# A change to a kernel

A Trainium2 kernel in raw Bass. Each change is traced through the code before it is run; then its result is given, and at the end why.

## The inputs

From the reference program:

~~~python
kernel_name = 'mk_cond_resid_d2_seqx_r2_c74ad0'
~~~

The reference program's inputs, by name, type and shape:

~~~text
x: float32 [16, 512, 512]
itok_B_0_8: int32 [16]
itok_B_0_7: int32 [16]
L0_cond_W1: float32 [10, 512, 128]
L0_cond_b1: float32 [10, 128]
L0_cond_W2: float32 [10, 128, 512]
L0_cond_b2: float32 [10, 512]
L0_cond_gamma: float32 [10, 512]
L0_cond_beta: float32 [10, 512]
L1_cond_W1: float32 [512, 2048]
L1_cond_b1: float32 [2048]
L1_cond_W2: float32 [2048, 384]
L1_cond_b2: float32 [384]
L1_cond_We: float32 [8, 2048, 128]
L1_cond_be: float32 [8, 128]
~~~

## The kernel

This version passes the check below. Parts that the changes do not touch are left out, as marked.

~~~python
import numpy as np
import concourse.bass as bass
from concourse import mybir
P = 128
class Pair:
    def __init__(self, index):
        self.index = index
    def batch(self, b):
# ... lines 9 to 14 stand in the diff
    ALU, ACT = mybir.AluOpType, mybir.ActivationFunctionType
    EPS = 1e-5
    BATCHES, TOK, D = x.shape
    HID = m_b1.shape[0] * m_b1.shape[1]
    SHARED, PART = m_w2.shape[1], m_we.shape[-1]
    LANGS, EXPERTS = a_w1.shape[0], m_we.shape[0]
    PAIRS = BATCHES // 2
    KC = D // P
    TT = TOK // P
    HC = HID // P
# ... lines 25 to 27 left out
    B11, B21, B22, T4, T1, T2, T3 = range(7)
    C11, C12, C22, C21 = range(4)
    place = [384]
    def sb(name, shape, dt=f32, over=None):
        size = 4
        for n in shape[1:]:
            size *= n
        at = place[0] if over is None else homes[over]
        if over is None:
            place[0] += (size + 31) // 32 * 32
        homes[name] = at
        return nc.alloc_sbuf_tensor_at(name, shape, dt, offset=at)
    homes = {}
    HI, LO = 0, 1
# ... lines 42 to 48 left out
    g_raw = sb("g_raw", [P, 2, 2, 2, 2, TOK], f32, "g")
    xTs = sb("xTs", [P, 2, 2, TOK], f32r)
    xTs_raw = sb("xTs_raw", [P, 2, 2, TOK], f32, "xTs")
    aw = sb("aw", [P, 2, 2, D], f32r)
    aw_raw = sb("aw_raw", [P, 2, 2, D], f32, "aw")
    h0 = sb("h0", [P, 2, TOK], f32r)
    h0_raw = sb("h0_raw", [P, 2, TOK], f32, "h0")
    b12 = sb("b12", [P, 2, TOK])
    t1 = sb("t1", [P, 2, TOK])
    s1, u2, q = (sb(n, [P, TOK]) for n in ("s1", "u2", "q"))
    x1 = sb("x1", [P, 2, TT, D])
    resid = sb("resid", [P, 2, TT, D])
    xs = sb("xs", [P, TT, D])
    vecs = sb("vecs", [P, 3, D])
    m_bias = sb("m_bias", [P, 2, D])
    a21 = sb("a21", [P, 2, 2 * P])
    ident = sb("ident", [P, P])
    m_b1_sb = sb("m_b1_sb", [P, HC])
    mean_var = sb("mean_var", [P, 2, TT, 2])
    var_eps = sb("var_eps", [P, 2 * TT])
    rstd = sb("rstd", [P, 2 * TT])
    stats = sb("stats", [P, 6])
# ... lines 71 to 76 stand in the diff
    up_a, up_b, up_c = (nc.alloc_psum_tensor(f"up_{n}", [P, TOK], f32) for n in "abc")
    down = [nc.alloc_psum_tensor(f"down{t}", [P, D], f32) for t in range(TT)]
    aux = nc.alloc_psum_tensor("aux", [P, TOK], f32)
    def sem(name):
        return nc.alloc_semaphore(name)
    def sems(name, n):
        return [sem(f"{name}{j}") for j in range(n)]
    in_w1, in_w2, in_w1raw = sems("in_w1_", 2), sems("in_w2_", 2), sems("in_w1raw_", 2)
    kept_w1, kept_w2 = sems("kept_w1_", 2), sems("kept_w2_", 2)
    in_e = [sems(f"in_e{b}_", 2) for b in range(2)]
    in_xT = [sems(f"in_xT{b}_", KC) for b in range(2)]
    in_x = [sems(f"in_x{b}_", TT) for b in range(2)]
    in_aw = [sems(f"in_aw{b}_", 2) for b in range(2)]
    in_b1, in_vec, in_gamma, in_mb = (sems(n, 2) for n in ("in_b1_", "in_vec", "in_gamma", "in_mb"))
    in_const = sem("in_const")
    out_done = [sems(f"out_done{b}_", TT) for b in range(2)]
    pe_p = [None, *sems("pe_p", 8)[1:]]
    pe_h, pe_y = sems("pe_h", 2), sems("pe_y", 2)
    pe_a1, pe_a2 = sem("pe_a1"), sem("pe_a2")
    pe_tr = sems("pe_tr", 2)
    act_s1, act_gelu, act_ghi = sem("act_s1"), sem("act_gelu"), sem("act_ghi")
    act_xhi, act_h0, act_h0hi = sem("act_xhi"), sem("act_h0"), sem("act_h0hi")
    act_b12, act_bhi, act_thi = sem("act_b12"), sem("act_bhi"), sem("act_thi")
    act_w1hi, act_w2hi = sem("act_w1hi"), sem("act_w2hi")
    dve_q, dve_u2, dve_c12, dve_c22, dve_c21 = (sem(n) for n in ("dve_q", "dve_u2", "dve_c12", "dve_c22", "dve_c21"))
    dve_glo, dve_xlo, dve_h0lo, dve_blo, dve_t = (sem(n) for n in ("dve_glo", "dve_xlo", "dve_h0lo", "dve_blo", "dve_t"))
    dve_u, dve_st, dve_mv, dve_var, dve_gm, dve_x1 = (
        sem(n) for n in ("dve_u", "dve_st", "dve_mv", "dve_var", "dve_gm", "dve_x1"))
    dve_out = sems("dve_out", 2)
# ... lines 106 to 111 stand in the diff
    def raw(ap):
        return ap.bitcast(f32)
    def xT_tile(m, b, k):
        return (g[:, b, k % 2, k // 2], g_raw[:, b, k % 2, k // 2]) if m is first else (xTs[:, k % 2], xTs_raw[:, k % 2])
    def aw_tile(m, b, n):
        return (xTs[:, n], xTs_raw[:, n]) if m is first and b == 1 else (aw[:, n], aw_raw[:, n])
    def h0_tile(m, b):
# ... lines 119 to 124 stand in the diff
        return resid[:, 1, n, :] if m is first and b == 1 else vecs[:, n, :]
    B2, GAMMA, BETA = range(3)
    def before(i):
        return pairs[i.index - 1]
    def group_done(eng, pr, b, k):
        if k % 2 == 0:
            eng.wait_ge(pe_h[b], pr.count(GROUPS // 2, k // 2 + 1))
        else:
            eng.wait_ge(pe_y[b], pr.count(2 * GROUPS, TT * (k // 2 + 1)))
    def slots_free(eng, i, b, k):
        if k >= 2:
            group_done(eng, i, b, k - 2)
        elif i is not first:
            group_done(eng, before(i), b, k - 2 + GROUPS)
# ... lines 139 to 144 stand in the diff
        return eng.matmul(bank, a_lo, b_hi, start=False, stop=closes, skip_group_check=True)
    def product(eng, bank, k, of_w, of_x, opens, closes):
        for c in range(2):
            s = slice(c * P, (c + 1) * P)
            last = three_passes(eng, bank[:, :], w1[:, k % 2, HI, of_w, s], w1[:, k % 2, LO, of_w, s],
                                bo[:, of_x, c, HI, :], bo[:, of_x, c, LO, :],
                                opens and c == 0, closes and c == 1)
        return last
    def pe_p1(eng, i, m, k):
        if i is first:
            eng.wait_ge(dve_w1, k + 1)
        else:
            eng.wait_ge(in_w1[k % 2], i.count(8 * GROUPS, 16 * (k // 2 + 1) - 8 * GROUPS))
        if k == 0:
            eng.wait_ge(dve_blo, i.count(6, 2))
            if i is not first:
                eng.wait_ge(act_b12, i.count(2, 2))
        if i is not first or k > 0:
# ... lines 163 to 169 stand in the diff
            eng.wait_ge(pool_tlo, i.count(8, 2))
            eng.wait_ge(dve_blo, i.count(6, 3))
            eng.wait_ge(dve_t, i.count(8, 4))
        if i is not first or k > 0:
# ... lines 174 to 180 stand in the diff
            eng.wait_ge(pool_tlo, i.count(8, TLO_ORDER.index((T2, 1)) + 1))
            eng.wait_ge(dve_blo, i.count(6, 5))
            eng.wait_ge(dve_t, i.count(8, 7))
        if m and k == GROUPS - 1:
            eng.wait_ge(act_b12, m.count(2, 1))
        if i is not first or k > 0:
            eng.wait_ge(dve_c21, i.count(GROUPS, k))
        product(eng, up_b, k, S2, T2, True, False).then_inc(pe_p[6], 1)
    def pe_p2(eng, i, k):
        if k == 0:
            eng.wait_ge(dve_blo, i.count(6, 6))
        eng.wait_ge(act_s1, i.count(GROUPS, k + 1))
        product(eng, up_a, k, A12, B21, False, True).then_inc(pe_p[2], 1)
    def pe_p3(eng, i, k):
        eng.wait_ge(dve_q, i.count(GROUPS, k + 1))
        product(eng, up_c, k, S4, B22, False, True).then_inc(pe_p[3], 1)
    def pe_p7(eng, i, k):
        eng.wait_ge(dve_u2, i.count(GROUPS, k + 1))
        product(eng, up_b, k, S3, T3, False, False).then_inc(pe_p[7], 1)
    def pe_p4(eng, i, k):
# ... lines 201 to 203 left out
        product(eng, up_b, k, A22, T4, False, True).then_inc(pe_p[4], 1)
    def pe_down(eng, pr, b, k):
# ... lines 206 to 212 left out
        cols = slice(b * PART, b * PART + D)
        for h in range(2):
            tile = (C11, C21)[h] if b == 0 else (C12, C22)[h]
            eng.wait_ge(dve_glo, pr.count(4 * GROUPS, 4 * k + tile + 1))
            for t in range(TT):
                if opens and h == 0:
                    if b == 1:
                        eng.wait_ge(dve_out[0], pr.count(4 * GROUPS, 2 * TT * (k // 2) + 2 * (t + 1)))
                    elif pr is not first or k > 0:
                        eng.wait_ge(dve_out[1], pr.count(2 * GROUPS, TT * (k // 2 - 1) + t + 1))
                s = slice(t * P, (t + 1) * P)
                last = three_passes(eng, down[t][:, :], g[:, b, k % 2, h, HI, s], g[:, b, k % 2, h, LO, s],
                                    w2[:, k % 2, h, HI, cols], w2[:, k % 2, h, LO, cols],
                                    opens and h == 0, closes and h == 1)
                if closes and h == 1:
                    last.then_inc(pe_y[b], 1)
        if opens:
# ... lines 230 to 257 stand in the diff
        last.then_inc(pe_tr[b], 1)
    def pe_step(eng, i, m, k):
        if i is not first or k > 0:
            pe_p1(eng, i, m, k)
        pe_p5(eng, i, m, k)
        if k == 0:
            if i is not first:
                eng.wait_ge(dve_c21, i.count(GROUPS, 0))
            pe_transpose(eng, i, 0, 2, up_b)
            eng.wait_ge(dve_blo, i.count(6, 4))
            eng.wait_ge(dve_t, i.count(8, 6))
            pe_transpose(eng, i, 0, 3)
        if m and k == GROUPS - 1:
            eng.wait_ge(dve_x1, m.count(2 * TT, 2 * TT))
            eng.wait_ge(dve_c21, i.count(GROUPS, k))
            pe_transpose(eng, m, 1, 0, up_b)
            eng.wait_ge(act_h0, m.count(2, 2))
            pe_transpose(eng, m, 0, 0)
# ... lines 276 to 318 left out
        if m and k == GROUPS - 1:
            eng.wait_ge(dve_blo, m.count(6, 2))
            eng.wait_ge(dve_t, m.count(8, 2))
            pe_transpose(eng, m, 1, 3)
    def act_first_sum(eng, i, k):
# ... lines 324 to 326 left out
        eng.copy(s1[:, :], up_a[:, :]).then_inc(act_s1, 1)
    def act_g(eng, i, k, tile):
# ... lines 329 to 338 left out
        values = g_raw[:, b, k % 2, h, LO, :]
        source = (up_a[:, :], u2[:, :], q[:, :], values)[tile]
        j = k + h * GROUPS
        eng.activation(values, source, ACT.Gelu, bias=m_b1_sb[:, j:j + 1]).then_inc(act_gelu, 1)
        eng.wait_ge(act_gelu, i.count(4 * GROUPS, 4 * k + tile + 1))
        eng.copy(g[:, b, k % 2, h, HI, :], values).then_inc(act_ghi, 1)
    def act_xT_hi(eng, m, b, k):
        tile, values = xT_tile(m, b, k)
        eng.wait_ge(in_xT[b][k], m.count(16, 16))
        eng.copy(tile[:, HI, :], values[:, LO, :]).then_inc(act_xhi, 1)
    def act_relu(eng, m, b, bank=aux):
        tile, values = h0_tile(m, b)
        eng.wait_ge(pe_a1, m.count(2 * KC, (b + 1) * KC))
        eng.wait_ge(in_b1[b], m.count(16, 16))
        if m is not first:
            eng.wait_ge(pe_a2, m.count(2 * TT, b * TT))
            if b == 0:
# ... lines 356 to 361 stand in the diff
        tile, values = aw_tile(m, b, n)
        eng.wait_ge(in_aw[b][n], m.count(16, 16))
        eng.copy(tile[:, HI, :], values[:, LO, :]).then_inc(aw_rounded, 1)
    def act_b12_copy(eng, m, c, bank=aux):
        eng.wait_ge(pe_tr[1], m.count(KC, c + 1))
        eng.copy(b12[:, c, :], bank[:, :]).then_inc(act_b12, 1)
    def act_b11_hi(eng, m, c, bank=aux):
        eng.wait_ge(pe_tr[0], m.count(KC, c + 1))
        eng.wait_ge(pe_p[1], m.count(GROUPS, 0))
        eng.copy(bo[:, B11, c, HI, :], bank[:, :]).then_inc(act_bhi, 1)
    def act_b22_hi(eng, m, c, bank=aux):
        eng.wait_ge(pe_tr[1], m.count(KC, 2 + c + 1))
        eng.wait_ge(pe_p[3], m.count(GROUPS, 0))
        eng.copy(bo[:, B22, c, HI, :], bank[:, :]).then_inc(act_bhi, 1)
    def act_b21_hi(eng, m, c, bank=aux):
        eng.wait_ge(pe_tr[0], m.count(KC, 2 + c + 1))
        eng.wait_ge(pe_p[2], m.count(GROUPS, 0))
        eng.copy(bo[:, B21, c, HI, :], bank[:, :]).then_inc(act_bhi, 1)
# ... lines 380 to 384 left out
    def act_t_hi(eng, m, of, c):
        eng.wait_ge(dve_t, m.count(8, T_ORDER.index((of, c)) + 1))
        eng.wait_ge(pe_p[T_PRODUCT[of]], m.count(GROUPS, 0))
        eng.copy(bo[:, of, c, HI, :], t_values(of, c)).then_inc(act_thi, 1)
    def act_w1_hi(eng, k):
        eng.wait_ge(pool_s, 4 * (k + 1))
        eng.copy(w1[:, k % 2, HI, :, :], w1_raw[:, k % 2, LO, :, :]).then_inc(act_w1hi, 1)
    def act_w2_hi(eng, k):
        eng.wait_ge(in_w2[k % 2], 16 * (k // 2 + 1))
        eng.copy(w2[:, k % 2, :, HI, PART:D], w2_raw[:, k % 2, :, LO, PART:D]).then_inc(act_w2hi, 1)
# ... lines 395 to 452 left out
    def dve_sum_u2(eng, i, k):
# ... lines 454 to 456 left out
        eng.tensor_tensor(u2[:, :], up_b[:, :], s1[:, :], ALU.add).then_inc(dve_u2, 1)
    def dve_sum_c12(eng, i, k):
        eng.wait_ge(pe_p[3], i.count(GROUPS, k + 1))
        eng.wait_ge(dve_u2, i.count(GROUPS, k + 1))
        eng.tensor_tensor(u2[:, :], up_c[:, :], u2[:, :], ALU.add).then_inc(dve_c12, 1)
    def dve_sum_c22(eng, i, k):
        eng.wait_ge(pe_p[7], i.count(GROUPS, k + 1))
        eng.wait_ge(dve_q, i.count(GROUPS, k + 1))
        eng.tensor_tensor(q[:, :], up_b[:, :], q[:, :], ALU.add).then_inc(dve_c22, 1)
    def dve_sum_c21(eng, i, k):
        eng.wait_ge(pe_p[4], i.count(GROUPS, k + 1))
        slots_free(eng, i, 0, k)
        eng.tensor_tensor(g_raw[:, 0, k % 2, 1, LO, :], up_b[:, :], s1[:, :], ALU.add).then_inc(dve_c21, 1)
    def dve_g_lo(eng, i, k, tile):
        b, h = ((0, 0), (1, 0), (1, 1), (0, 1))[tile]
        eng.wait_ge(act_ghi, i.count(4 * GROUPS, 4 * k + tile + 1))
        eng.tensor_tensor(g[:, b, k % 2, h, LO, :], g_raw[:, b, k % 2, h, LO, :],
                          raw(g[:, b, k % 2, h, HI, :]), ALU.subtract).then_inc(dve_glo, 1)
    def dve_down_sum(eng, pr, b, k):
        for t in range(TT):
            eng.wait_ge(pe_y[b], pr.count(2 * GROUPS, TT * (k // 2) + t + 1))
            if k == 1:
                eng.wait_ge(pool_res, pr.count(2 * TT, b * TT + t + 1))
            if b == 0:
                if k > 1:
                    eng.wait_ge(dve_out[0], pr.count(4 * GROUPS, 2 * TT * (k // 2 - 1) + 2 * (t + 1)))
                eng.tensor_tensor(resid[:, 0, t, SHARED:D], down[t][:, 0:PART], resid[:, 0, t, SHARED:D],
                                  ALU.add).then_inc(dve_out[0], 1)
                eng.tensor_tensor(resid[:, 0, t, 0:SHARED], down[t][:, PART:D], resid[:, 0, t, 0:SHARED],
                                  ALU.add).then_inc(dve_out[0], 1)
            else:
                if k > 1:
                    eng.wait_ge(dve_out[1], pr.count(2 * GROUPS, TT * (k // 2 - 1) + t + 1))
                eng.tensor_tensor(resid[:, 1, t, :], down[t][:, :], resid[:, 1, t, :],
# ... lines 491 to 514 stand in the diff
        eng.bn_aggr(mean_var[:, b, t, :], stats[:, :]).then_inc(dve_mv, 1)
        eng.wait_ge(dve_mv, m.count(2 * TT, n))
        eng.tensor_scalar(var_eps[:, n - 1:n], mean_var[:, b, t, 1:2], EPS, None, ALU.add).then_inc(dve_var, 1)
        if t == 0:
# ... lines 519 to 524 stand in the diff
        eng.wait_ge(dve_gm, m.count(2 * TT, n))
        eng.scalar_tensor_tensor(out=x1[:, b, t, :], in0=x1[:, b, t, :], scalar=rstd[:, n - 1:n],
                                 in1=xs_tile(m, b, t), op0=ALU.mult, op1=ALU.add).then_inc(dve_x1, 1)
    def dve_b_lo(eng, m, of, c, bank=aux):
        eng.wait_ge(act_bhi, m.count(6, (B11, B22, B21).index(of) * 2 + c + 1))
        eng.tensor_tensor(bo[:, of, c, LO, :], bank[:, :], raw(bo[:, of, c, HI, :]),
                          ALU.subtract).then_inc(dve_blo, 1)
    def dve_t1(eng, m, c, bank=aux):
        eng.wait_ge(act_b12, m.count(2, c + 1))
        eng.wait_ge(pool_tlo, m.count(8, 0))
        eng.tensor_tensor(t1[:, c, :], b12[:, c, :], bank[:, :], ALU.subtract).then_inc(dve_t, 1)
    def dve_t3_t2(eng, m, c, bank=aux):
        eng.wait_ge(act_bhi, m.count(6, 2 + c + 1))
        eng.wait_ge(pe_p[7], m.count(GROUPS, 0))
        eng.tensor_tensor(bo_raw[:, T3, c, LO, :], bank[:, :], b12[:, c, :], ALU.subtract).then_inc(dve_t, 1)
        eng.wait_ge(pe_a2, m.count(2 * TT, 2 * TT))
        eng.wait_ge(dve_t, m.count(8, c + 1))
        eng.tensor_tensor(t2_raw(c), bank[:, :], t1[:, c, :], ALU.subtract).then_inc(dve_t, 1)
    def dve_t4(eng, m, c, bank=aux):
        eng.wait_ge(act_bhi, m.count(6, 4 + c + 1))
        eng.wait_ge(pe_p[4], m.count(GROUPS, 0))
        eng.wait_ge(dve_t, m.count(8, T_ORDER.index((T2, c)) + 1))
        eng.tensor_tensor(bo_raw[:, T4, c, LO, :], bank[:, :], t2_raw(c), ALU.subtract).then_inc(dve_t, 1)
    def dve_w1_lo(eng, k):
        eng.wait_ge(act_w1hi, k + 1)
        eng.tensor_tensor(w1[:, k % 2, LO, :, :], w1_raw[:, k % 2, LO, :, :], raw(w1[:, k % 2, HI, :, :]),
                          ALU.subtract).then_inc(dve_w1, 1)
    def dve_w2_lo(eng, k):
        eng.wait_ge(act_w2hi, k + 1)
        eng.tensor_tensor(w2[:, k % 2, :, LO, PART:D], w2_raw[:, k % 2, :, LO, PART:D],
                          raw(w2[:, k % 2, :, HI, PART:D]), ALU.subtract).then_inc(dve_w2, 1)
    def dve_step(eng, i, m, k):
# ... lines 557 to 608 left out
        if m and k in ADAPTER_DOWN:
            b, t = ADAPTER_DOWN[k]
            dve_add_adapter(eng, m, b, t, up_a)
            dve_add_adapter(eng, m, b, t + 1, up_c)
        if i is first and k < GROUPS - 1:
            dve_w1_lo(eng, k + 1)
        if m and k in ADAPTER_DOWN:
            b, t = ADAPTER_DOWN[k]
            dve_moments(eng, m, b, t)
            dve_moments(eng, m, b, t + 1)
        if i is first and k == 0:
            dve_w2_lo(eng, 0)
        if m and k == GROUPS - 1:
            dve_b_lo(eng, m, B11, 1)
            dve_t1(eng, m, 1)
            dve_t3_t2(eng, m, 0, up_c)
            dve_b_lo(eng, m, B22, 0, up_c)
        dve_g_lo(eng, i, k, C12)
        dve_g_lo(eng, i, k, C22)
        if i is first and k % 2 == 1 and k > 1:
# ... lines 629 to 647 stand in the diff
        eng.tensor_tensor(rstd[:, n - 1:n], var_eps[:, n - 1:n], minus_half[:, :], ALU.pow).then_inc(pool_rstd, 1)
    def pool_residual(eng, i, b, t):
        eng.wait_ge(dve_x1, i.count(2 * TT, 2 * TT))
        eng.wait_ge(in_mb[b], i.count(16, 32))
        if i is not first:
            eng.wait_ge(out_done[b][t], i.count(16, 0))
        eng.tensor_tensor(resid[:, b, t, :], x1[:, b, t, :], m_bias[:, b, :], ALU.add).then_inc(pool_res, 1)
    def pool_expert(eng, i, b, k):
        cols = slice(0, PART) if b == 0 else slice(D, WIDE)
        hi, values = w2[:, k % 2, :, HI, cols], w2_raw[:, k % 2, :, LO, cols]
        eng.wait_ge(in_e[b][k % 2], i.count(8 * GROUPS, 16 * (k // 2 + 1)))
        eng.tensor_tensor(hi, values, ones[:, :, :].to_broadcast([P, 2, PART]), ALU.mult).then_inc(pool_eh[b], 1)
        eng.wait_ge(pool_eh[b], i.count(GROUPS, k + 1))
        eng.tensor_tensor(w2[:, k % 2, :, LO, cols], values, raw(hi), ALU.subtract).then_inc(pool_e[b], 1)
    def pool_t_lo(eng, m, of, c):
        eng.wait_ge(act_thi, m.count(8, T_ORDER.index((of, c)) + 1))
        eng.tensor_tensor(bo[:, of, c, LO, :], t_values(of, c), raw(bo[:, of, c, HI, :]),
                          ALU.subtract).then_inc(pool_tlo, 1)
    def pool_weight_sums(eng, k):
        w = w1_raw[:, k % 2, LO]
        eng.wait_ge(in_w1raw[k % 2], 48 * (k // 2 + 1))
        eng.tensor_tensor(w[:, S1, :], a21[:, k % 2, :], w[:, A22, :], ALU.add).then_inc(pool_s, 1)
        eng.tensor_tensor(w[:, S3, :], w[:, A11, :], a21[:, k % 2, :], ALU.subtract).then_inc(pool_s, 1)
        eng.wait_ge(pool_s, 4 * k + 1)
        eng.tensor_tensor(w[:, S2, :], w[:, S1, :], w[:, A11, :], ALU.subtract).then_inc(pool_s, 1)
        eng.wait_ge(pool_s, 4 * k + 3)
        eng.tensor_tensor(w[:, S4, :], w[:, A12, :], w[:, S2, :], ALU.subtract).then_inc(pool_s, 1)
# ... lines 675 to 718 left out
    def load_xT(eng, m, b, k):
        if m is not first:
            eng.wait_ge(pe_a1, m.count(2 * KC, b * KC + k // 2 * 2))
        eng.dma_start(xT_tile(m, b, k)[1][:, LO, :], xT[m.batch(b), k, :, :]).then_inc(in_xT[b][k], 16)
    def load_aw(eng, m, b, n, language):
        if m is not first:
            if n == 0:
                eng.wait_ge(pe_a1, m.count(2 * KC, b * KC))
            else:
                eng.wait_ge(pe_a2, m.count(2 * TT, b * TT))
        src = a_w1 if n == 0 else a_w2
        eng.dma_start(aw_tile(m, b, n)[1][:, LO, :], src[language, :, :]).then_inc(in_aw[b][n], 16)
    def load_b1(eng, m, b, language):
        if m is not first:
# ... lines 733 to 740 stand in the diff
        if m is not first:
            eng.wait_ge(dve_gm, m.count(2 * TT, b * TT))
        eng.dma_start(vec_tile(m, b, GAMMA), a_gamma[language, :, :].to_broadcast([P, D])).then_inc(in_gamma[b], 16)
    def load_x(eng, m, b, ts=range(TT)):
        for t in ts:
            if m is not first:
                eng.wait_ge(dve_x1, m.count(2 * TT, (b - 1) * TT + t + 1))
            eng.dma_start(xs_tile(m, b, t), x[m.batch(b), t * P:(t + 1) * P, :]).then_inc(in_x[b][t], 16)
    def load_expert_bias(eng, m, b, expert_id):
        eng.wait_ge(pool_res, m.count(2 * TT, 0))
# ... lines 751 to 753 left out
    def load_w1_raw(eng, k):
# ... lines 755 to 757 left out
        w = w1_raw[:, k % 2, LO]
# ... lines 759 to 761 left out
    def keep_w1(eng, k):
        eng.wait_ge(dve_w1, k + 1)
        eng.dma_start(raw(w1_kept[k, :, :, :, :]), raw(w1[:, k % 2, :, :, :])).then_inc(kept_w1[k % 2], 16)
    def load_w1(eng, i, k):
        eng.wait_ge(kept_w1[k % 2], 8 * GROUPS)
        eng.wait_ge(pe_p[4], i.count(GROUPS, k - 1))
        eng.dma_start(raw(w1[:, k % 2, :, :, :]), raw(w1_kept[k, :, :, :, :])).then_inc(in_w1[k % 2], 16)
    def load_w2_raw(eng, k):
# ... lines 770 to 773 left out
        eng.dma_start(w2_raw[:, k % 2, :, LO, PART:D], m_w2_groups[k, :, :, :]).then_inc(in_w2[k % 2], 16)
# ... lines 775 to 794 left out
    def language_of(eng, m, b):
        return eng.value_load(lang[0:1, m.batch(b):m.batch(b) + 1], min_val=0, max_val=LANGS - 1)
# ... lines 797 to 802 left out
    def sp_pair(eng, i, m, after, ids):
# ... lines 804 to 808 left out
        for k in range(GROUPS):
# ... lines 810 to 853 left out
            if m and k == 1:
                load_xT_pair(eng, m, 1, 0)
                load_aw(eng, m, 1, 0, language_b)
# ... lines 857 to 867 left out
    def load_xT_pair(eng, m, b, k):
        if m:
            load_xT(eng, m, b, k)
            load_xT(eng, m, b, k + 1)
    def run(eng, step):
        for n, i in enumerate(pairs):
            for k in range(GROUPS):
                step(eng, i, pairs[n + 1] if n + 1 < PAIRS else None, k)
# ... lines 876 to 901 stand in the diff
            experts = expert_ids(eng, first)
            load_experts(eng, 0, experts)
            for b in range(2):
                eng.dma_start(m_bias[:, b, 0:SHARED], m_b2.to_broadcast([P, SHARED])).then_inc(in_mb[b], 16)
                load_expert_bias(eng, first, b, experts[b])
# ... lines 907 to 909 left out
            ids = experts, language_of(eng, pairs[1], 0)
            for n, i in enumerate(pairs):
                ids = sp_pair(eng, i, pairs[n + 1] if n + 1 < PAIRS else None,
                              pairs[n + 2] if n + 2 < PAIRS else None, ids)
            for b in range(2):
                store(eng, last_pair, b)
            for b in range(2):
                for t in range(TT):
# ... lines 918 to 1007 stand in the diff
            dve_sum_c21(eng, last_pair, GROUPS - 1)
            dve_g_lo(eng, last_pair, GROUPS - 1, C21)
            dve_down_sum(eng, last_pair, 0, GROUPS - 1)
            dve_down_sum(eng, last_pair, 1, GROUPS - 1)
        @block.gpsimd
        def _(eng):
# ... lines 1014 to 1038 stand in the diff
           L1_cond_We, L1_cond_be):
    import concourse.bacc as bacc
    from concourse.bass_utils import run_bass_kernel_spmd
    B, S, D = x.shape
    L, _, A = L0_cond_W1.shape
    HID = L1_cond_W1.shape[1]
    E, _, PART = L1_cond_We.shape
    KC, HC = D // P, HID // P
    c = np.ascontiguousarray
    arrays = {
        "xT": c(np.asarray(x).transpose(0, 2, 1).reshape(B, KC, P, S)),
# ... lines 1050 to 1052 left out
        "a_w1": c(np.asarray(L0_cond_W1).reshape(L, KC, P, A).transpose(0, 2, 1, 3).reshape(L, P, KC * A)),
# ... lines 1054 to 1071 left out
~~~

## The check

Each version is built for the chip and then run in the instruction-level simulator with its race detector on. The run must end, and the outputs must be finite and agree with the reference within bounds. A version can fail by a data race, a semaphore race, a deadlock, NaN or inf, wrong values, a read of memory that it has not written, or a refusal by the build. The simulator fills memory that was never written with NaN and refuses most reads of bytes that still belong to an earlier tile. The race detector takes semaphore waits and drains, with what follows from them, as order. Queue order serves between TensorE's matmuls and transposes, except in the row-tile case below; on another engine it does not order a compute instruction's write after an earlier compute instruction's read, whatever the distance. It also counts as data races, when nothing orders them, two engines on one PSUM bank and 32-partition quadrant, reads included; two matmuls from different row tiles of one tiling mode into one bank and quadrant; and two Pool instructions in which different Q7 cores both read or both write the same 16 partitions, the cores being counted from each operand's start partition. A wait on an engine's compute instruction covers its earlier compute instructions. Most reads of SBUF or PSUM bytes last written under another tensor's name are refused, padding included.

## Change 1, to the kernel above

~~~diff
--- before.py
+++ after.py
@@ -9,6 +9,8 @@
         return self.index * 2 + b
     def count(self, per_pair, extra):
         return self.index * per_pair + extra
+    def front(self, per_pair, extra):
+        return (self.index - 1) * per_pair + extra
 def build(nc, xT, x, lang, expert, a_w1, a_b1, a_w2, a_b2, a_gamma, a_beta,
           m_w1, m_b1, m_w2, m_b2, m_we, m_be, out):
     f32, f32r = mybir.dt.float32, mybir.dt.float32r
@@ -71,6 +73,7 @@
     a_b1_sb = sb("a_b1_sb", [P, 2])
     spare = sb("spare", [P, 1])
     ones = sb("ones", [P, 1, 1])
+    ones_row = sb("ones_row", [P, P])
     minus_half = sb("minus_half", [P, 1])
     w1_kept = nc.dram_tensor("w1_kept", [GROUPS, P, 2, 7, 2 * P], f32r, kind="Internal").ap()
     w2_kept = nc.dram_tensor("w2_kept", [GROUPS, P, 2, 2, SHARED], f32r, kind="Internal").ap()
@@ -106,6 +109,7 @@
     dve_w1, dve_w2 = sem("dve_w1"), sem("dve_w2")
     pool_c, pool_ident, aw_rounded, aw_split = sem("pool_c"), sem("pool_ident"), sem("aw_rounded"), sem("aw_split")
     pool_xb, pool_rstd, pool_res, pool_tlo = sem("pool_xb"), sem("pool_rstd"), sem("pool_res"), sem("pool_tlo")
+    pool_first_xb, pool_first_beta = sem("pool_first_xb"), sem("pool_first_beta")
     pool_eh, pool_e, pool_s = sems("pool_eh", 2), sems("pool_e", 2), sem("pool_s")
     pairs = [Pair(n) for n in range(PAIRS)]
     first, last_pair = pairs[0], pairs[-1]
@@ -119,6 +123,8 @@
         return (bo[:, T4, 1], bo_raw[:, T4, 1]) if m is first and b == 1 else (h0[:, :], h0_raw[:, :])
     def t2_raw(c):
         return h0_raw[:, c, :]
+    def x_b2_tile(t):
+        return g_raw[:, 0, t % 2, t // 2, HI, :]
     def xs_tile(m, b, t):
         return resid[:, 0, t, :] if m is first and b == 1 else xs[:, t, :]
     def vec_tile(m, b, n):
@@ -139,6 +145,8 @@
     ADAPTER_UP = {0: (0, 0), 1: (0, 2), 2: (1, 0), 3: (1, 2)}
     ADAPTER_DOWN = {2: (0, 0), 3: (0, 2), 4: (1, 0), 5: (1, 2)}
     ADAPTER_WEIGHTS = {0: (0, 0), 1: (0, 1), 2: (1, 0), 4: (1, 1)}
+    FIRST_BANKS = down, (up_b, down[0], down[3], aux)
+    WARMING = 20
     def three_passes(eng, bank, a_hi, a_lo, b_hi, b_lo, opens, closes):
         eng.matmul(bank, a_hi, b_hi, start=opens, stop=False, skip_group_check=True)
         eng.matmul(bank, a_hi, b_lo, start=False, stop=False, skip_group_check=True)
@@ -163,7 +171,7 @@
             eng.wait_ge(act_gelu, i.count(4 * GROUPS, 4 * (k - 1) + C11 + 1))
         if m and k - 1 in ADAPTER_DOWN:
             b, t = ADAPTER_DOWN[k - 1]
-            eng.wait_ge(dve_u, m.count(2 * TT, b * TT + t + 1))
+            eng.wait_ge(dve_u, m.front(2 * TT, b * TT + t + 1))
         product(eng, up_a, k, A11, B11, True, False).then_inc(pe_p[1], 1)
     def pe_p5(eng, i, m, k):
         if k == 0:
@@ -174,7 +182,7 @@
             eng.wait_ge(dve_c12, i.count(GROUPS, k))
         if m and k - 1 in ADAPTER_DOWN:
             b, t = ADAPTER_DOWN[k - 1]
-            eng.wait_ge(dve_u, m.count(2 * TT, b * TT + t + 2))
+            eng.wait_ge(dve_u, m.front(2 * TT, b * TT + t + 2))
         product(eng, up_c, k, S1, T1, True, False).then_inc(pe_p[5], 1)
     def pe_p6(eng, i, m, k):
         if k == 0:
@@ -230,28 +238,51 @@
             last.then_inc(pe_h[b], 1)
     def pe_adapter_up(eng, m, b, k, bank=aux):
         if k == 0:
-            eng.wait_ge(aw_split, m.count(4, 2 * b + 1))
-            if m is not first:
-                if b == 0:
-                    eng.wait_ge(dve_blo, m.count(6, 0))
-                    eng.wait_ge(dve_t, m.count(8, 0))
-                else:
-                    eng.wait_ge(act_h0, m.count(2, 1))
-        eng.wait_ge(dve_xlo, m.count(2 * KC, b * KC + k + 1))
+            eng.wait_ge(aw_split, m.front(4, 2 * b + 1))
+            if b == 0:
+                eng.wait_ge(dve_blo, m.count(6, 0))
+                eng.wait_ge(dve_t, m.count(8, 0))
+            else:
+                eng.wait_ge(act_h0, m.count(2, 1))
+        eng.wait_ge(dve_xlo, m.front(2 * KC, b * KC + k + 1))
         tile, wt = xT_tile(m, b, k)[0], aw_tile(m, b, 0)[0]
         s = slice(k * P, (k + 1) * P)
         three_passes(eng, bank[:, :], wt[:, HI, s], wt[:, LO, s], tile[:, HI, :], tile[:, LO, :],
                      k == 0, k == KC - 1).then_inc(pe_a1, 1)
     def pe_adapter_down(eng, m, b, t, bank):
         if t == 0:
-            eng.wait_ge(aw_split, m.count(4, 2 * b + 2))
-            eng.wait_ge(dve_h0lo, m.count(2, b + 1))
-        if m is first and b == 1:
-            eng.wait_ge(dve_u, t + 1)
+            eng.wait_ge(aw_split, m.front(4, 2 * b + 2))
+            eng.wait_ge(dve_h0lo, m.front(2, b + 1))
         h, wt = h0_tile(m, b)[0], aw_tile(m, b, 1)[0]
         s = slice(t * P, (t + 1) * P)
         three_passes(eng, bank[:, :], h[:, HI, s], h[:, LO, s], wt[:, HI, :], wt[:, LO, :],
                      True, True).then_inc(pe_a2, 1)
+    def pe_first_up(eng, b, bank):
+        eng.wait_ge(in_aw[b][0], 16)
+        wt = aw_tile(first, b, 0)[1]
+        for k in range(KC):
+            eng.wait_ge(in_xT[b][k], 16)
+            eng.matmul(bank[:, :], wt[:, LO, k * P:(k + 1) * P], xT_tile(first, b, k)[1][:, LO, :],
+                       start=k == 0, stop=k == KC - 1, skip_group_check=True).then_inc(pe_a1, 1)
+    def pe_first_tile(eng, b, t, bank):
+        s = slice(t * P, (t + 1) * P)
+        if b == 0:
+            eng.wait_ge(pool_first_xb, t + 1)
+            eng.matmul(bank[:, :], ident[:, :], x_b2_tile(t), start=True, stop=False, skip_group_check=True)
+        else:
+            eng.wait_ge(in_x[1][t], 16)
+            if t > 0:
+                eng.wait_ge(dve_x1, 1 if t == 1 else TT)
+            eng.matmul(bank[:, :], ident[:, :], xs_tile(first, 1, t), start=True, stop=False, skip_group_check=True)
+            if t == 0:
+                eng.wait_ge(in_vec[1], 32)
+            eng.matmul(bank[:, :], ones_row[0:1, :], vec_tile(first, 1, B2)[0:1, :], start=False, stop=False,
+                       skip_group_check=True)
+        if t == 0:
+            eng.wait_ge(act_h0, b + 1)
+            eng.wait_ge(in_aw[b][1], 16)
+        eng.matmul(bank[:, :], h0_tile(first, b)[1][:, LO, s], aw_tile(first, b, 1)[1][:, LO, :],
+                   start=False, stop=True, skip_group_check=True).then_inc(pe_a2, 1)
     def pe_transpose(eng, m, b, c, bank=aux):
         for t in range(TT):
             last = eng.transpose(bank[:, t * P:(t + 1) * P], x1[:, b, t, c * P:(c + 1) * P], ident[:, :])
@@ -356,6 +387,8 @@
                 eng.wait_ge(dve_t, m.count(8, 0))
                 eng.wait_ge(pool_tlo, m.count(8, 0))
         eng.activation(values[:, LO, :], bank[:, :], ACT.Relu, bias=a_b1_sb[:, b:b + 1]).then_inc(act_h0, 1)
+        if m is first:
+            return
         eng.wait_ge(act_h0, m.count(2, b + 1))
         eng.copy(tile[:, HI, :], values[:, LO, :]).then_inc(act_h0hi, 1)
     def act_aw_hi(eng, m, b, n):
@@ -491,24 +524,20 @@
                                   ALU.add).then_inc(dve_out[1], 1)
     def dve_xT_lo(eng, m, b, k):
         tile, values = xT_tile(m, b, k)
-        eng.wait_ge(act_xhi, m.count(2 * KC, b * KC + k + 1))
+        eng.wait_ge(act_xhi, m.front(2 * KC, b * KC + k + 1))
         eng.tensor_tensor(tile[:, LO, :], values[:, LO, :], raw(tile[:, HI, :]), ALU.subtract).then_inc(dve_xlo, 1)
     def dve_h0_lo(eng, m, b):
         tile, values = h0_tile(m, b)
-        eng.wait_ge(act_h0hi, m.count(2, b + 1))
+        eng.wait_ge(act_h0hi, m.front(2, b + 1))
         eng.tensor_tensor(tile[:, LO, :], values[:, LO, :], raw(tile[:, HI, :]), ALU.subtract).then_inc(dve_h0lo, 1)
-    def dve_aw_lo(eng, m, b, n):
-        tile, values = aw_tile(m, b, n)
-        eng.wait_ge(aw_rounded, m.count(4, 2 * b + n + 1))
-        eng.tensor_tensor(tile[:, LO, :], values[:, LO, :], raw(tile[:, HI, :]), ALU.subtract).then_inc(aw_split, 1)
     def dve_add_adapter(eng, m, b, t, bank):
         n = b * TT + t + 1
         eng.wait_ge(pe_a2, m.count(2 * TT, n))
-        eng.wait_ge(pool_xb, m.count(4 * TT, 2 * n))
+        eng.wait_ge(pool_xb, m.front(4 * TT, 2 * n))
         eng.tensor_tensor(x1[:, b, t, :], bank[:, :], x1[:, b, t, :], ALU.add).then_inc(dve_u, 1)
     def dve_moments(eng, m, b, t):
         n = b * TT + t + 1
-        eng.wait_ge(dve_u, m.count(2 * TT, n))
+        eng.wait_ge(dve_u, m.front(2 * TT, n))
         eng.bn_stats(stats[:, :], x1[:, b, t, :]).then_inc(dve_st, 1)
         eng.wait_ge(dve_st, m.count(2 * TT, n))
         eng.memset(spare[:, :], 0.0)
@@ -519,6 +548,26 @@
             eng.wait_ge(in_gamma[b], m.count(16, 16))
         eng.scalar_tensor_tensor(out=x1[:, b, t, :], in0=x1[:, b, t, :], scalar=mean_var[:, b, t, 0:1],
                                  in1=vec_tile(m, b, GAMMA), op0=ALU.subtract, op1=ALU.mult).then_inc(dve_gm, 1)
+    def dve_first_moments(eng, b, t, bank):
+        n = b * TT + t + 1
+        eng.wait_ge(pe_a2, n)
+        eng.bn_stats(stats[:, :], bank[:, :]).then_inc(dve_st, 1)
+        eng.wait_ge(dve_st, n)
+        eng.memset(spare[:, :], 0.0)
+        eng.bn_aggr(mean_var[:, b, t, :], stats[:, :]).then_inc(dve_mv, 1)
+        eng.wait_ge(dve_mv, n)
+        eng.tensor_scalar(var_eps[:, n - 1:n], mean_var[:, b, t, 1:2], EPS, None, ALU.add).then_inc(dve_var, 1)
+        if t == 0:
+            eng.wait_ge(in_gamma[b], 16)
+        eng.scalar_tensor_tensor(out=bank[:, :], in0=bank[:, :], scalar=mean_var[:, b, t, 0:1],
+                                 in1=vec_tile(first, b, GAMMA), op0=ALU.subtract, op1=ALU.mult).then_inc(dve_gm, 1)
+    def dve_first_finish(eng, b, t, bank):
+        n = b * TT + t + 1
+        eng.wait_ge(pool_first_beta, n)
+        eng.wait_ge(pool_rstd, n)
+        eng.wait_ge(dve_gm, n)
+        eng.scalar_tensor_tensor(out=x1[:, b, t, :], in0=bank[:, :], scalar=rstd[:, n - 1:n],
+                                 in1=x1[:, b, t, :], op0=ALU.mult, op1=ALU.add).then_inc(dve_x1, 1)
     def dve_finish(eng, m, b, t):
         n = b * TT + t + 1
         eng.wait_ge(pool_rstd, m.count(2 * TT, n))
@@ -629,19 +678,29 @@
             dve_w2_lo(eng, k)
     def pool_aw_lo(eng, m, b, n):
         tile, values = aw_tile(m, b, n)
-        eng.wait_ge(aw_rounded, m.count(4, 2 * b + n + 1))
+        eng.wait_ge(aw_rounded, m.front(4, 2 * b + n + 1))
         eng.tensor_tensor(tile[:, LO, :], values[:, LO, :], raw(tile[:, HI, :]), ALU.subtract).then_inc(aw_split, 1)
     def pool_biases(eng, m, b, t):
         n = 2 * (b * TT + t)
         eng.wait_ge(in_x[b][t], m.count(16, 16))
         if t == 0:
             eng.wait_ge(in_vec[b], m.count(32, 32))
-            if m is not first:
-                eng.wait_ge(pool_res, m.count(2 * TT, (b - 1) * TT))
-                eng.wait_ge(pe_tr[b], m.count(KC, 0))
+            eng.wait_ge(pool_res, m.count(2 * TT, (b - 1) * TT))
+            eng.wait_ge(pe_tr[b], m.count(KC, 0))
         eng.tensor_tensor(x1[:, b, t, :], xs_tile(m, b, t), vec_tile(m, b, B2), ALU.add).then_inc(pool_xb, 1)
-        eng.wait_ge(pool_xb, m.count(4 * TT, n + 1))
+        eng.wait_ge(pool_xb, m.front(4 * TT, n + 1))
         eng.tensor_tensor(xs_tile(m, b, t), xs_tile(m, b, t), vec_tile(m, b, BETA), ALU.add).then_inc(pool_xb, 1)
+    def pool_first_x_b2(eng, t):
+        eng.wait_ge(in_x[0][t], 16)
+        if t == 0:
+            eng.wait_ge(in_vec[0], 32)
+        eng.tensor_tensor(x_b2_tile(t), xs_tile(first, 0, t), vec_tile(first, 0, B2), ALU.add).then_inc(pool_first_xb, 1)
+    def pool_first_x_beta(eng, b, t):
+        if b == 1:
+            eng.wait_ge(in_x[1][t], 16)
+            if t == 0:
+                eng.wait_ge(in_vec[1], 32)
+        eng.tensor_tensor(x1[:, b, t, :], xs_tile(first, b, t), vec_tile(first, b, BETA), ALU.add).then_inc(pool_first_beta, 1)
     def pool_rsqrt(eng, m, b, t):
         n = b * TT + t + 1
         eng.wait_ge(dve_var, m.count(2 * TT, n))
@@ -733,8 +792,10 @@
             eng.wait_ge(act_h0, m.count(2, b - 1))
         eng.dma_start(a_b1_sb[:, b:b + 1], a_b1[language, :, :]).then_inc(in_b1[b], 16)
     def load_biases(eng, m, b, language):
-        if m is not first:
-            eng.wait_ge(pool_xb, m.count(4 * TT, 2 * b * TT))
+        if m is pairs[1] and b == 0:
+            eng.wait_ge(pool_first_beta, 2 * TT)
+        elif m is not first:
+            eng.wait_ge(pool_xb, m.front(4 * TT, 2 * b * TT))
         for n, src in ((B2, a_b2), (BETA, a_beta)):
             eng.dma_start(vec_tile(m, b, n), src[language, :, :].to_broadcast([P, D])).then_inc(in_vec[b], 16)
     def load_gamma(eng, m, b, language):
@@ -876,26 +937,18 @@
     with nc.Block() as block:
         @block.sync
         def _(eng):
-            for k in range(KC):
-                load_xT(eng, first, 0, k)
-            language = [language_of(eng, first, b) for b in range(2)]
-            load_aw(eng, first, 0, 0, language[0])
-            load_b1(eng, first, 0, language[0])
-            load_aw(eng, first, 0, 1, language[0])
-            load_x(eng, first, 0, (0,))
-            load_biases(eng, first, 0, language[0])
-            load_x(eng, first, 0, (1,))
-            load_gamma(eng, first, 0, language[0])
-            load_x(eng, first, 0, (2, 3))
-            for k in range(KC):
-                load_xT(eng, first, 1, k)
-            load_aw(eng, first, 1, 0, language[1])
-            load_b1(eng, first, 1, language[1])
-            load_aw(eng, first, 1, 1, language[1])
-            load_biases(eng, first, 1, language[1])
-            load_x(eng, first, 1, (0, 1))
-            load_gamma(eng, first, 1, language[1])
-            load_x(eng, first, 1, (2, 3))
+            language = language_of(eng, first, 0)
+            load_aw(eng, first, 0, 0, language)
+            load_b1(eng, first, 0, language)
+            load_aw(eng, first, 0, 1, language)
+            load_biases(eng, first, 0, language)
+            load_gamma(eng, first, 0, language)
+            language = language_of(eng, first, 1)
+            load_aw(eng, first, 1, 0, language)
+            load_b1(eng, first, 1, language)
+            load_aw(eng, first, 1, 1, language)
+            load_biases(eng, first, 1, language)
+            load_gamma(eng, first, 1, language)
             load_w1_raw(eng, 0)
             eng.dma_start(m_b1_sb[:, :], m_b1).then_inc(in_const, 16)
             load_w2_raw(eng, 0)
@@ -918,90 +971,80 @@
                     eng.wait_ge(out_done[b][t], 16 * PAIRS)
         @block.tensor
         def _(eng):
-            for k in range(KC):
-                pe_adapter_up(eng, first, 0, k)
+            eng.wait_ge(pool_ident, 1)
+            for _ in range(WARMING):
+                eng.transpose(up_c[:, 0:P], ident[:, :], ident[:, :])
+            pe_first_up(eng, 0, aux)
             for t in range(TT):
-                pe_adapter_down(eng, first, 0, t, down[t])
-            for k in range(KC):
-                pe_adapter_up(eng, first, 1, k, up_a)
+                pe_first_tile(eng, 0, t, FIRST_BANKS[0][t])
+            pe_first_up(eng, 1, up_a)
             for t in range(TT):
-                pe_adapter_down(eng, first, 1, t, down[t])
-            eng.wait_ge(pool_ident, 1)
-            eng.wait_ge(dve_x1, TT)
-            pe_transpose(eng, first, 0, 0, up_b)
-            pe_transpose(eng, first, 0, 1, up_c)
-            eng.wait_ge(act_h0, 2)
-            pe_p1(eng, first, pairs[1], 0)
-            eng.wait_ge(dve_x1, 2 * TT)
-            for c in range(KC):
-                pe_transpose(eng, first, 1, c, down[c])
+                if t == 2:
+                    eng.wait_ge(dve_x1, TT)
+                    pe_transpose(eng, first, 0, 0, down[1])
+                    pe_transpose(eng, first, 0, 1, down[2])
+                pe_first_tile(eng, 1, t, FIRST_BANKS[1][t])
+            for t in range(TT):
+                if t == TT - 1:
+                    eng.wait_ge(act_h0, 2)
+                    pe_p1(eng, first, pairs[1], 0)
+                eng.wait_ge(dve_x1, TT + t + 1)
+                for c, bank in ((0, up_c), (1, up_b)):
+                    last = eng.transpose(bank[:, t * P:(t + 1) * P], x1[:, 1, t, c * P:(c + 1) * P], ident[:, :])
+                    if t == TT - 1:
+                        last.then_inc(pe_tr[1], 1)
+            pe_transpose(eng, first, 1, 2, down[0])
+            pe_transpose(eng, first, 1, 3, down[3])
             run(eng, pe_step)
             pe_down(eng, last_pair, 0, GROUPS - 1)
             pe_down(eng, last_pair, 1, GROUPS - 2)
             pe_down(eng, last_pair, 1, GROUPS - 1)
         @block.scalar
         def _(eng):
-            act_xT_hi(eng, first, 0, 0)
-            act_xT_hi(eng, first, 0, 1)
-            act_xT_hi(eng, first, 0, 2)
-            act_xT_hi(eng, first, 0, 3)
-            act_aw_hi(eng, first, 0, 0)
-            act_aw_hi(eng, first, 0, 1)
+            for b in range(2):
+                for k in range(KC):
+                    load_xT(eng, first, b, k)
+                load_x(eng, first, b)
             act_relu(eng, first, 0)
-            for k in range(KC):
-                act_xT_hi(eng, first, 1, k)
-            act_aw_hi(eng, first, 1, 0)
-            act_aw_hi(eng, first, 1, 1)
             act_relu(eng, first, 1, up_a)
-            act_b11_hi(eng, first, 0, up_b)
-            act_b11_hi(eng, first, 1, up_c)
+            act_b11_hi(eng, first, 0, down[1])
+            act_b11_hi(eng, first, 1, down[2])
             act_w1_hi(eng, 0)
-            act_w2_hi(eng, 0)
-            act_b12_copy(eng, first, 0, down[0])
-            act_b12_copy(eng, first, 1, down[1])
-            act_b22_hi(eng, first, 0, down[2])
+            act_b12_copy(eng, first, 0, up_c)
+            act_b12_copy(eng, first, 1, up_b)
             act_t_hi(eng, first, T1, 0)
             act_t_hi(eng, first, T1, 1)
+            act_b22_hi(eng, first, 0, down[0])
             act_b22_hi(eng, first, 1, down[3])
             act_t_hi(eng, first, T3, 0)
             act_t_hi(eng, first, T2, 0)
             act_t_hi(eng, first, T3, 1)
             act_t_hi(eng, first, T2, 1)
+            act_w2_hi(eng, 0)
             eng.wait_ge(in_const, 16)
             run(eng, act_step)
             act_g(eng, last_pair, GROUPS - 1, C21)
         @block.vector
         def _(eng):
-            dve_xT_lo(eng, first, 0, 0)
-            dve_xT_lo(eng, first, 0, 1)
-            dve_xT_lo(eng, first, 0, 2)
-            dve_xT_lo(eng, first, 0, 3)
-            dve_aw_lo(eng, first, 0, 0)
-            dve_aw_lo(eng, first, 0, 1)
-            dve_h0_lo(eng, first, 0)
             for t in range(TT):
-                dve_add_adapter(eng, first, 0, t, down[t])
-                dve_moments(eng, first, 0, t)
+                dve_first_moments(eng, 0, t, FIRST_BANKS[0][t])
                 if t > 0:
-                    dve_finish(eng, first, 0, t - 1)
-                    dve_xT_lo(eng, first, 1, t - 1)
-            dve_xT_lo(eng, first, 1, 3)
-            dve_finish(eng, first, 0, 3)
-            dve_h0_lo(eng, first, 1)
-            dve_b_lo(eng, first, B11, 0, up_b)
-            dve_b_lo(eng, first, B11, 1, up_c)
+                    dve_first_finish(eng, 0, t - 1, FIRST_BANKS[0][t - 1])
+            dve_first_finish(eng, 0, 3, FIRST_BANKS[0][3])
             for t in range(TT):
-                dve_add_adapter(eng, first, 1, t, down[t])
-                dve_moments(eng, first, 1, t)
+                dve_first_moments(eng, 1, t, FIRST_BANKS[1][t])
+                if t > 0:
+                    dve_first_finish(eng, 1, t - 1, FIRST_BANKS[1][t - 1])
                 if t == 1:
+                    dve_b_lo(eng, first, B11, 0, down[1])
+                    dve_b_lo(eng, first, B11, 1, down[2])
+                if t == 2:
                     dve_w1_lo(eng, 0)
-                if t > 0:
-                    dve_finish(eng, first, 1, t - 1)
-            dve_finish(eng, first, 1, 3)
-            dve_t1(eng, first, 0, up_b)
-            dve_t1(eng, first, 1, up_c)
-            dve_t3_t2(eng, first, 0, down[2])
-            dve_b_lo(eng, first, B22, 0, down[2])
+            dve_first_finish(eng, 1, 3, FIRST_BANKS[1][3])
+            dve_t1(eng, first, 0, down[1])
+            dve_t1(eng, first, 1, down[2])
+            dve_t3_t2(eng, first, 0, down[0])
+            dve_b_lo(eng, first, B22, 0, down[0])
             dve_t3_t2(eng, first, 1, down[3])
             dve_b_lo(eng, first, B22, 1, down[3])
             run(eng, dve_step)
@@ -1014,25 +1057,22 @@
             eng.memset(minus_half[:, :], -0.5).then_inc(pool_c, 1)
             eng.memset(ident[:, :], 0.0).then_inc(pool_c, 1)
             eng.memset(ones[:, :, :], 1.0).then_inc(pool_c, 1)
-            eng.wait_ge(pool_c, 3)
+            eng.memset(ones_row[:, :], 1.0).then_inc(pool_c, 1)
+            eng.wait_ge(pool_c, 4)
             eng.affine_select(out=ident[:, :], in_=ident[:, :], compare_op=ALU.not_equal, fill=1.0,
                               base=0, pattern=[[-1, P]], channel_multiplier=1).then_inc(pool_ident, 1)
-            pool_biases(eng, first, 0, 0)
             for t in range(TT):
-                if t < TT - 1:
-                    pool_biases(eng, first, 0, t + 1)
-                if t == TT - 1:
-                    pool_aw_lo(eng, first, 1, 0)
+                pool_first_x_b2(eng, t)
+            for t in range(TT):
+                pool_first_x_beta(eng, 0, t)
                 pool_rsqrt(eng, first, 0, t)
-            pool_aw_lo(eng, first, 1, 1)
-            for t in range(TT):
-                pool_biases(eng, first, 1, t)
             pool_weight_sums(eng, 0)
             for t in range(TT):
+                pool_first_x_beta(eng, 1, t)
                 pool_rsqrt(eng, first, 1, t)
-            pool_weight_sums(eng, 1)
             for of, c in TLO_ORDER[:6]:
                 pool_t_lo(eng, first, of, c)
+            pool_weight_sums(eng, 1)
             run(eng, pool_step)
 def kernel(x, itok_B_0_8, itok_B_0_7, L0_cond_W1, L0_cond_b1, L0_cond_W2, L0_cond_b2,
            L0_cond_gamma, L0_cond_beta, L1_cond_W1, L1_cond_b1, L1_cond_W2, L1_cond_b2,
~~~

### Trace

1. Diff, hunk by hunk.
- `front` is added: `(index - 1) * per_pair + extra`.
- `ones_row` [P, P] f32 adds 512 bytes per partition.
- Semaphores `pool_first_xb` and `pool_first_beta` are added.
- `x_b2_tile(t)` is `g_raw[:, 0, t % 2, t // 2, HI, :]`.
- `FIRST_BANKS` and `WARMING` are added.
- Waits on `dve_u`, `aw_split`, `dve_xlo`, `dve_h0lo`, `act_xhi`, `act_h0hi`, `aw_rounded` and `pool_xb` move from `count` to `front`.
- `pe_first_up`, `pe_first_tile`, `dve_first_moments`, `dve_first_finish`, `pool_first_x_b2` and `pool_first_x_beta` replace the split path for the first pair; `act_relu` returns early; `dve_aw_lo` goes.
- `load_biases` gets a wait for `pairs[1]`, b 0.
- xT and x loads of the first pair move to the scalar queue.
- The prologues of tensor, scalar, vector and gpsimd are reordered onto new banks.

2. Space. D = TOK = 512 follows from the transposes and tile shapes. With PART 128 as a trial, w2 is 32*640 = 20480. From 384: w1 28672, w2 20480, bo 57344, g 32768, xTs 8192, aw 8192, h0 4096, b12 and t1 8192, s1/u2/q 6144, x1 16384, resid 16384, xs 8192, vecs 6144, m_bias 4096, a21 2048, ident 512 give 228224. Small tensors add about 350, then 512, so about 229090 against 229376. It fits on that trial. Lines 42 to 48 are not printed, so the total stays partly assumed.

3. Do the `front` counts match increments? The first pair no longer calls `act_xT_hi`, `act_aw_hi`, `dve_xT_lo`, `dve_h0_lo`, `dve_add_adapter`, `pool_biases` or `pool_aw_lo`, and `act_relu` returns before `act_h0hi`. For pairs[1], `m.front(2 * TT, 1)` is 1, the first increment of `dve_u`. `pool_xb` for b 1 of pairs[1] is 8, its four b 0 tiles at two each. Meanwhile `pe_a1` still gets 8, `pe_a2` 8, `act_h0` 2, and `dve_st`, `dve_mv`, `dve_var`, `dve_gm`, `pool_rstd` and `dve_x1` 8 each, so their `count` users agree. Uses in omitted lines cannot be checked.

4. Names and first writers. xT, aw and x are loaded by DMA under g_raw, aw_raw or xTs_raw, xs and resid, and read under those names. `x_b2_tile` is written by Pool under g_raw and read by PE under g_raw, in the HI half, while xT sits in LO. h0 values are written raw LO by ACT and read raw LO. `ones_row` is memset before `pool_c` reaches 4, which `affine_select` awaits, and PE waits `pool_ident` 1 first: initialised.

5. Operands. fp32 matmuls take K = 128, M = 128, N = 512, one bank. The bias matmul has K = 1 from partition 0: `ones_row[0:1, :]` against `vec_tile(first, 1, B2)[0:1, :]` gives [128, 512]. It is row group 0 only, between full-array matmuls into the same bank, all on the TensorE queue, so no pair comes from different row tiles of one mode. DVE instructions have one PSUM tensor input each (`bank`), as the Trainium skill's PSUM page allows, and write fp32 to PSUM. Pool touches only SBUF.

6. Arithmetic. Identity times x+b2, plus h0ᵀ·W2, is the pre-norm value. DVE forms (u − mean)·gamma in the bank, then times rstd plus x1, where Pool put x+beta. That equals the old `dve_finish`, whose `xs_tile` held x+beta. Batch 1 adds b2 through the ones row. Within each bank the opening matmul has `start=True` and the rest do not, so nothing is lost.

7. Banks on the PE, b 0. `aux` is read by relu; tiles go to down[0..3]. For b 1, tile 0 uses up_b, untouched. Tile 1 writes down[0] after `dve_x1` 1, which is `dve_first_finish(0, 0)`. At t = 2 `dve_x1` 4 frees down[1..3]; two transposes fill down[1] and down[2], tile 2 takes down[3]. Tile 3 takes aux, freed by the earlier `act_h0` 1.

8. The final transposes: t = 0 waits `dve_x1` 5, so up_b (tile (1,0)) is free; up_c held only warm-up output. t = 3 waits 8 before its writes. Then down[0] was freed at 6 and down[3] at 7. `pe_p1` writes up_a after `act_h0` 2, which ended relu's read. No bank overlap remains there.

9. Handover to the steady loop. `pe_p5` writes up_c, whose B12 half is read by ACT. It waits `dve_t` 4; DVE's second `dve_t1` waited `act_b12` 2, so both up_c and up_b copies ended. The transpose into up_b follows that. aux was last read by `dve_first_finish(1, 3)`, covered by `dve_x1` 8. down[1] and down[2] are read by `dve_t1`; `pe_down` waits `dve_glo`, a later DVE instruction, which covers those reads and, through `act_bhi` 4, ACT's of down[0] and down[3].

10. ACT against DVE on a bank: `dve_b_lo` B11 waits `act_bhi` 1, 2; `dve_t3_t2` waits 3, 4. `dve_t3_t2` overwrites h0_raw after `pe_a2` 8, so PE has finished with the b 0 h0.

11. Deadlock? DVE at b 1, t = 1 waits `act_bhi`, hence `pe_tr[0]`, hence PE's t = 2, which needs only `dve_x1` 4, already given. `dve_w1_lo(0)` needs `act_w1hi`, which needs `pool_s` 4, before Pool's b 1 work and after a DMA. `pe_p1` needs `dve_w1` 1 and `dve_blo` 2, both before DVE's moments (1,3), whose tile PE issued earlier. Pool's six `pool_t_lo` need `act_thi` 1 to 6, from `dve_t` 1 to 6 in the prologue. `weight_sums(1)` comes after; no prologue instruction awaits `pool_s` 8. No cycle appears.

12. Overwrites by pairs[1]. vecs B2 and BETA wait `pool_first_beta` 8, after all Pool reads; PE reads batch 1's copy in resid. `pool_residual` waits `dve_x1` 8, which follows `pe_a2` 8 and `pool_first_beta` 8. xs waits `dve_x1` 5 and up. xTs[:, 1], the W2 of batch 1, needs `pe_a2` 8, while `load_xT` itself waits only `pe_a1` 8; the covering wait would lie in omitted SP lines. The dependency existed before: `pe_adapter_down` read the same half after the same `pe_a1`. Candidates such as `load_aw`'s `pe_a2` 8 keep their force, and the two moved ones, `dve_w1` 1 and `pool_xb` 16, did not cover it before either. Left unproven by printed lines, without sign of a new gap.

13. Pool's x1 write precedes DVE's read by `pool_first_beta` n; rstd by `pool_rstd` n; stats reuse by `dve_mv` n. These hold.

14. Weighing: no fault followed to a failure. The riskiest new access is the reuse of down[0], down[3], up_b and aux by PE under DVE's in-place work; `eng.wait_ge(dve_x1, 1 if t == 1 else TT)` and `eng.wait_ge(dve_x1, TT + t + 1)` close it. Residual risk lies in the SBUF sum and omitted lines. The forecast is a pass.

Verdict before the run: it passes the check (chance of passing: 82 in 100).

### Result

The version passed the check.

## Why change 1 passed

A near version failed with a data race:

~~~text
PsumBankConflict: PSUM bank conflict (core 0): PE WRITE(down0) and the earlier DVE READ(down0) both use PSUM bank 3, partitions 0-31, and nothing orders them: the earlier instruction is DVE instruction #11 and engine PE is only synchronized with DVE instructions through #0.
[cut]
~~~

From that version to this one:

~~~diff
--- before.py
+++ after.py
@@ -272,4 +272,6 @@
         else:
             eng.wait_ge(in_x[1][t], 16)
+            if t > 0:
+                eng.wait_ge(dve_x1, 1 if t == 1 else TT)
             eng.matmul(bank[:, :], ident[:, :], xs_tile(first, 1, t), start=True, stop=False, skip_group_check=True)
             if t == 0:
~~~

The place most likely to break is the reuse of `down[0]` for tile (1, 1). `FIRST_BANKS[1]` is `(up_b, down[0], down[3], aux)`. `down[0]` has already held tile (0, 0), which DVE normalises in place and reads last in `dve_first_finish(eng, 0, 0, ...)`.

PE has no other DVE wait before that tile, because the prologue's `eng.wait_ge(dve_x1, TT)` runs only at `t == 2`. The added `eng.wait_ge(dve_x1, 1 if t == 1 else TT)` supplies it: `dve_x1` reaches 1 when that finish completes.

The near version lacked exactly these two lines. Its message names PE `WRITE(down0)`, an earlier DVE `READ(down0)` in bank 3 and DVE instruction #11, with PE synchronized only through #0. Counting from one without waits, `dve_first_moments` issues five instructions. Two tiles make ten, so #11 is likely the finish of tile (0, 0).

For tiles 2 and 3 the prologue's wait already gives `dve_x1` 4, and `aux` was freed by `act_h0` 1.

The deciding rule is that a semaphore must order two engines on one bank and quadrant. It comes from the PSUM skill page and the message. What the near version would do on a chip is not run.

The trace in hindsight. The forecast was right. Step 7 decided it: "Tile 1 writes down[0] after `dve_x1` 1, which is `dve_first_finish(0, 0)`" is the ordering whose removal failed in the near version, and step 14 quotes the same line. Recounted: 228224 bytes, `dve_x1` 5 to 8 in the last transposes, `pe_a2` 8 and `act_bhi` 4 all hold.

Steps 2 and 12 rested on left-out lines. Step 2 assumed `PART` and the small tensors. Step 12 left open which wait protects `xTs[:, 1]`. The pass settles, for the build and the simulator, that the tensors fit and that no race is reported there; it does not show which omitted wait does the ordering.

To carry over. When a change gives a PSUM bank a second tile while another engine still works on the first in place, find that engine's last read of the bank and check that the new writer waits, directly or through other engines, on that instruction or a later compute instruction of that engine, per tile, starting with the earliest reuse.
